# A change to a kernel

A Trainium2 kernel in raw Bass. Each change is traced through the code before it is run; then its result is given, and at the end why.

## The inputs

From the reference program:

~~~python
kernel_name = 'mk_decoder_postln_d1_seqx_r4_9d6765'
~~~

The reference program's inputs, by name, type and shape:

~~~text
x: float32 [16, 256, 256]
ctx_1024: float32 [16, 256, 256]
L0_attn_norm_w: float32 [256]
L0_attn_skip_w: float32 [512, 256]
L0_attn_in_w: float32 [512, 256]
L0_attn_conv_w: float32 [512, 1, 4]
L0_attn_conv_b: float32 [512]
L0_attn_Wd1: float32 [64, 512]
L0_attn_Wd2_w: float32 [512, 64]
L0_attn_Wd2_b: float32 [512]
L0_attn_WB: float32 [16, 512]
L0_attn_WC: float32 [16, 512]
L0_attn_A_log: float32 [512, 16]
L0_attn_W_D: float32 [512]
L0_attn_out_w: float32 [256, 512]
L0_xattn_Wq_w: float32 [256, 256]
L0_xattn_Wq_b: float32 [256]
L0_xattn_Wk_w: float32 [256, 256]
L0_xattn_Wk_b: float32 [256]
L0_xattn_Wv_w: float32 [256, 256]
L0_xattn_Wv_b: float32 [256]
L0_xattn_Wo_w: float32 [256, 256]
L0_xattn_Wo_b: float32 [256]
L0_ffn_gate_w: float32 [15, 256]
L0_ffn_fc1_w: float32 [15, 512, 256]
L0_ffn_fc1_b: float32 [15, 512]
L0_ffn_geglu_mult: float32 [15, 256]
L0_ffn_fc2_w: float32 [15, 256, 256]
L0_ffn_fc2_b: float32 [15, 256]
L0_ffn_s_fc1_w: float32 [1024, 256]
L0_ffn_s_fc1_b: float32 [1024]
L0_ffn_s_geglu_mult: float32 [512]
L0_ffn_s_fc2_w: float32 [256, 512]
L0_ffn_s_fc2_b: float32 [256]
~~~

## The kernel

This version passes the check below. Parts that the changes do not touch are left out, as marked.

~~~python
import numpy as np
import concourse.bass as bass
from concourse import mybir
from contextlib import ExitStack
F32 = mybir.dt.float32
BF16 = mybir.dt.bfloat16
ALU = mybir.AluOpType
ACT = mybir.ActivationFunctionType
AXX = mybir.AxisListType.X
P = 128
B, L, D = 16, 256, 256
T = B * L
TT = L // P
NT = T // P
DC = D // P
EI = 512
EC = EI // P
# ... lines 18 to 25 left out
ITERS = EC * NQ
# ... lines 27 to 34 left out
EPS = 1e-5
NE, TOPK, FE, FS = 15, 3, 256, 512
FEC, FSC = FE // P, FS // P
# ... lines 38 to 42 left out
HC = NH // DC
HG = 4
SCALE = DK ** -0.5
XW = D + 16
# ... lines 47 to 63 left out
def mamba_phase(nc, dram, X, ident, qk):
    with ExitStack() as ctx:
        def sb(name, shape, dt=F32):
            return ctx.enter_context(nc.sbuf_tensor(name, shape, dt))
# ... lines 68 to 73 left out
        w_db = sb("w_db", [P, EC, DD + NBC])
        w_d2 = sb("w_d2", [ZK, EI])
        w_out = sb("w_out", [P, EC, D])
        norm_w = sb("norm_w", [P, DC])
        conv_w = sb("conv_w", [P, EC, TAPS])
        conv_b = sb("conv_b", [P, EC])
        w_D = sb("w_D", [P, EC])
        a_log = sb("a_log", [P, EC, NQ, JB])
        a_neg = sb("a_neg", [P, EC, NQ, JB])
        conv_diag = sb("conv_diag", [P, EC, TAPS, P])
        d_diag = sb("d_diag", [P, EC, P])
# ... lines 85 to 94 left out
        xin = sb("xin", [P, EC, TAPS - 1 + L])
        skip_raw = sb("skip_raw", [P, EC, L])
        zcor = skip_raw
        u = [qk.common[0][:, 0, :, :], sb("u1", [P, EC, L])]
        skip = [qk.common[0][:, 1, :, :], sb("skip1", [P, EC, L])]
        db = sb("db", [ZK, L])
        zabs = sb("zabs", [P, EC, L])
        zexp = sb("zexp", [P, EC, L])
        zln = sb("zln", [P, EC, L])
# ... lines 104 to 110 left out
        inject = sb("inject", [P, RING, JB, L])
        h_pool = sb("h_pool", [P, 2, JB, L])
        hc = sb("hc", [P, HCS, JB, L])
        y_gated = sb("y_gated", [P, EC, L])
# ... lines 115 to 122 stand in the diff
        dup_dram = nc.dram_tensor("dup_rows", (B, 2, 2, P, 2 * L), F32, kind="Internal").ap()
        bc_dram = nc.dram_tensor("bc_rows", (B, MB, 2 * NQ * L), F32, kind="Internal").ap()
        x_first, x_next, x_in, w_first, w_loaded, w_last = (
            sem(n) for n in ("x_first", "x_next", "x_in", "w_first", "w_loaded", "w_last"))
# ... lines 127 to 130 left out
        f_xn, f_tr, f_xnT, f_in, f_xin, f_skip, f_skip_raw, f_conv, f_u = (
            sem("f_" + n) for n in ("xn", "tr", "xnT", "in", "xin", "skip", "skip_raw", "conv", "u"))
# ... lines 133 to 135 left out
        bc_read = [sem(f"bc_read{j}") for j in range(2)]
        delta_dup = [sem(f"delta_dup{j}") for j in range(2)]
        dx_dup = [sem(f"dx_dup{j}") for j in range(2)]
        s_decay, s_inject, s_h, s_hc, s_hc_pool, s_sum, s_sum_pool = (
# ... lines 140 to 147 stand in the diff
            return nq in POOL_HC[c]
        pool_upto = [0]
        for k in range(B * ITERS):
            pool_upto.append(pool_upto[-1] + by_pool(k))
# ... lines 152 to 168 left out
        def as_parts(rows):
            return rows.bitcast(BF16).rearrange("p q (x t) -> p (q x) t", t=L).rearrange("p (c a) t -> p c a t", a=PARTS)
# ... lines 171 to 176 left out
        bo, bo_rest = res[0:PARTS, 0, :], res[0:PARTS, 1, :]
        bo_hi = y_gated[0:PARTS, 0, 0:D // 2].bitcast(BF16)
# ... lines 179 to 183 left out
        def _(sp):
            x_t = dram["x"].rearrange("b (s p) d -> p (b s) d", p=P)
            sp.dma_start(X[:, FIRST, 0:D], x_t[:, FIRST, :]).then_inc(x_first, 16)
# ... lines 187 to 195 left out
            sp.dma_start(X[:, NEXT, 0:D], x_t[:, NEXT, :]).then_inc(x_next, 16)
            sp.wait_ge(w_loaded, 16 * W_LATER)
            for q in range(1, 4):
                part = slice(q * NT // 4, (q + 1) * NT // 4)
                sp.dma_start(X[:, part, 0:D], x_t[:, part, :]).then_inc(x_in, 16)
# ... lines 201 to 237 left out
            def spread_chunk(to, which, c, done):
                for m in range(MB):
                    sp.dma_start(to[m * EB:(m + 1) * EB, :, c, :],
# ... lines 241 to 275 left out
            def stack(to, c, of, order):
                of_v = of[0].rearrange("(h d) (c a t) -> d c h a t", d=DK, c=DC, a=PARTS)
                for i, part in enumerate(order):
                    sp.dma_start(to[i * DK:(i + 1) * DK, c * HC:(c + 1) * HC, :], of_v[:, c, :, part, :]
# ... lines 280 to 284 left out
            sp.wait_ge(out_done, B - 1)
# ... lines 286 to 299 left out
        def _(g):
# ... lines 301 to 340 left out
            def rope(to, value, other, cos, sin, done, n):
                nc.gpsimd.tensor_tensor(to, value, cos, ALU.mult)
                for c in range(DC):
                    last = nc.gpsimd.tensor_tensor(other[:, c, :], value[:, 1 - c, :], sin[:, c, :], ALU.mult)
                link(last)
                nc.gpsimd.tensor_tensor(to, to, other, ALU.add).then_inc(done, n)
# ... lines 347 to 368 left out
        def _(act):
# ... lines 370 to 376 left out
            def root(part, n):
# ... lines 378 to 380 left out
                nc.scalar.activation(nt2[:, part], nt2[:, part], ACT.Exp, scale=-0.5).then_inc(root_made, 1)
            def norm_x(b):
                if b >= 1:
                    act.wait_ge(f_tr, b)
                for s in range(TT):
                    t = b * TT + s
                    last = nc.scalar.activation(xn[:, s, :], X[:, t, 0:D], ACT.Copy, scale=rstd[:, t:t + 1])
                last.then_inc(f_xn, 1)
            def scale_xT(b):
                act.wait_ge(f_tr, b + 1)
                for c in range(DC):
                    last = nc.scalar.activation(xnT[:, c, :], ps_a[:, c, :], ACT.Copy, scale=norm_w[:, c:c + 1])
                last.then_inc(f_xnT, 1)
            def take_xin(b, hf):
                act.wait_ge(f_in, b * 2 + hf + 1)
                nc.scalar.activation(xin[:, hf * 2:hf * 2 + 2, TAPS - 1:], (ps_a if hf else ps_b)[:, :, :],
                                     ACT.Copy).then_inc(f_xin, 1)
            def take_skip(b, hf):
                act.wait_ge(f_skip, b * 2 + hf + 1)
                src = ps_h[0][:, hf * 2:hf * 2 + 2, :] if b == 0 else (ps_a if hf else ps_b)[:, :, :]
                nc.scalar.activation(skip_raw[:, hf * 2:hf * 2 + 2, :], src,
                                     ACT.Copy).then_inc(f_skip_raw, 1)
            def silus(b):
# ... lines 404 to 407 left out
                if b >= 2:
                    act.wait_ge(gated, (b - 1) * EC)
                for n, c in enumerate(CONV_ORDER):
                    if n % 2 == 0:
                        act.wait_ge(f_conv, b * 2 + n // 2 + 1)
                    nc.scalar.activation(u[q][:, c, :], (ps_b if c // 2 else ps_a)[:, c % 2, :], ACT.Silu,
                                         bias=conv_b[:, c:c + 1]).then_inc(f_u, 1)
# ... lines 415 to 417 left out
                nc.scalar.activation(skip[q][:, :, :], skip_raw[:, :, :], ACT.Silu).then_inc(f_u, 1)
# ... lines 419 to 421 left out
            def take_db(b):
# ... lines 423 to 425 left out
                nc.scalar.activation(db[0:DD + NBC, :], ps_a[0:DD + NBC, 0, :], ACT.Copy).then_inc(f_db_sb, 1)
            def softplus_exp(b, hf):
# ... lines 428 to 432 left out
                nc.scalar.activation(zabs[:, at, :], src[:, :, :], ACT.Abs, scale=2.0).then_inc(f_zabs, 1)
                act.wait_ge(f_zabs, n)
                nc.scalar.activation(zexp[:, at, :], zabs[:, at, :], ACT.Exp, scale=-1.0).then_inc(f_zexp, 1)
            def softplus_log(b, hf):
                at, n = slice(hf * 2, hf * 2 + 2), b * 2 + hf + 1
                act.wait_ge(f_zexp, n)
                nc.scalar.activation(zcor[:, at, :], zexp[:, at, :], ACT.Identity, bias=1.0).then_inc(f_zcor, 1)
                act.wait_ge(f_zcor, n * 2 - 1)
                nc.scalar.activation(zln[:, at, :], zcor[:, at, :], ACT.Ln).then_inc(f_zln, 1)
                nc.scalar.activation(zcor[:, at, :], zcor[:, at, :], ACT.Identity, scale=-1.0,
                                     bias=1.0).then_inc(f_zcor, 1)
            def take_delta(b, hf):
                n = b * 2 + hf
                act.wait_ge(f_sp, n + 1)
# ... lines 447 to 463 stand in the diff
                b, i = divmod(k, ITERS)
                c, nq = divmod(i, NQ)
                if k == 0:
                    act.wait_ge(delta_first, 16 * MB)
# ... lines 468 to 474 left out
                for j in range(JB):
                    last = nc.scalar.activation(ps_h[k % 2][:, j, :], delta_n[c // 2][:, j, c % 2, :], ACT.Exp,
                                                scale=a_neg[:, c, nq, j:j + 1])
                last.then_inc(s_decay, 1)
            def take_k(n):
                act.wait_ge(qk.p_k, n + 1)
                for c in range(DC):
                    last = nc.scalar.activation(k_rows[n][:, c, :], ps_h[1][:, n % 2 * DC + c, :], ACT.Identity,
                                                bias=qk.bk[:, c:c + 1])
                last.then_inc(qk.kb_made, 1)
            def take_turned_q(n):
                act.wait_ge(qk.p_tr, n + 1)
                act.wait_ge(f_skip, B * 2)
                nc.scalar.activation(q_turned[n], (ps_a, ps_b)[n][:, :, :], ACT.Copy).then_inc(f_xnT, 1)
            def take_q(n):
# ... lines 490 to 492 left out
                for c in range(DC):
                    last = nc.scalar.activation(q_rows[n][:, c, :], (ps_a, ps_b)[n][:, c, :], ACT.Identity,
                                                bias=qk.bq[:, c:c + 1], scale=SCALE)
# ... lines 496 to 527 left out
            for hf in range(2):
                take_skip(1, hf)
            act.wait_ge(rstd_made, 3)
            for k in range(B * ITERS):
# ... lines 532 to 537 stand in the diff
                    take_db(b + 1)
                if front and i in (5, 7):
                    softplus_exp(b + 1, (i - 5) // 2)
                if front and i == 8:
# ... lines 542 to 549 stand in the diff
                    norm_x(b + 2)
                if entry and i == 11:
                    scale_xT(b + 2)
                if entry and i in (12, 13):
# ... lines 554 to 567 stand in the diff
            def mean_square(part, n):
                chain = Chain(v, init_chain, n * 6, 3)
                v.wait_ge((x_first, x_next, x_in)[n], 16 * 3 if n == 2 else 16)
                for t in range(part.start, part.stop):
                    last = nc.vector.bn_stats(x_stats[:, t, :], X[:, t, 0:D])
# ... lines 573 to 578 left out
                nc.vector.scalar_tensor_tensor(ms[:, part], nt1[:, part], EPS, x_mv[:, part, 1],
                                               ALU.add, ALU.add).then_inc(ms_made, 1)
            def refine(part, n):
                v.wait_ge(root_made, roots_at(n) + 2)
                chain = Chain(v, init_chain, n * 6 + 3, 3)
                chain.link(nc.vector.tensor_tensor(nt1[:, part], nt2[:, part], nt2[:, part], ALU.mult))
                chain.link(nc.vector.tensor_tensor(nt1[:, part], nt1[:, part], ms[:, part], ALU.mult))
                chain.link(nc.vector.tensor_scalar(nt1[:, part], nt1[:, part], -0.5, 1.5, ALU.mult, ALU.add))
                chain.close()
# ... lines 588 to 593 stand in the diff
                for k in range(TAPS):
                    nc.vector.tensor_scalar(conv_diag[:, c, k, :], ident[:, :], conv_w[:, c, k:k + 1], None,
                                            ALU.mult)
                last = nc.vector.tensor_scalar(d_diag[:, c, :], ident[:, :], w_D[:, c:c + 1], None, ALU.mult)
# ... lines 598 to 603 left out
            def split_bo():
                chain = Chain(v, diag_made, A_MADE, BO_STEPS)
                chain.link(nc.vector.tensor_copy(bo_hi, bo))
                chain.link(nc.vector.tensor_scalar(bo_rest, bo_hi, ident[0:PARTS, 0:1], None, ALU.mult))
                for k in range(1, PARTS):
                    chain.link(nc.vector.tensor_tensor(bo, bo, bo_hi, ALU.subtract))
                    chain.link(nc.vector.tensor_copy(bo_hi, bo))
                    chain.link(nc.vector.scalar_tensor_tensor(bo_rest, bo_hi, ident[0:PARTS, k:k + 1], bo_rest,
                                                              ALU.mult, ALU.add))
# ... lines 613 to 618 left out
            def make_dx(b, hf):
# ... lines 620 to 623 left out
                v.wait_ge(f_u, b * (EC + 1) + EC)
                nc.vector.tensor_tensor(dx[:, :, :], (ps_b if hf else ps_a)[:, :, :], u[b % 2][:, at, :],
                                        ALU.mult).then_inc(f_dx, 1)
            def scan(k):
# ... lines 628 to 636 left out
                nc.vector.tensor_tensor_scan(
                    out.rearrange("p j t -> p (j t)"), ps_h[k % 2][:, :, :].rearrange("p j t -> p (j t)"),
                    inject[:, k % RING, :, :].rearrange("p j t -> p (j t)"), 0.0, ALU.mult,
                    ALU.add).then_inc(s_h, 1)
# ... lines 641 to 651 left out
            def gate(b, c):
                k = b * ITERS + c * NQ + NQ - 1
                v.wait_ge(s_sum, hc_count(k))
                v.wait_ge(s_sum_pool, pool_count(k))
                v.wait_ge(f_u, (b + 1) * (EC + 1))
                if b == 0 and c == 0:
# ... lines 658 to 707 stand in the diff
                chain.link(nc.vector.tensor_copy(part[:, :, 0, :], value))
                chain.link(nc.vector.tensor_tensor(value, value, part[:, :, 0, :], ALU.subtract))
                chain.link(nc.vector.tensor_copy(part[:, :, 1, :], value))
# ... lines 711 to 718 stand in the diff
                v.wait_ge(qk.kb_made, n + 1)
                split(k_rows[n], k_parts[n], 18 + 4 * n, qk.k_split)
            make_dx(0, 1)
            v.wait_ge(qk.kr_made, AHEAD)
            v.wait_ge(qk.p_k, AHEAD)
            for k in range(B * ITERS):
                b, i = divmod(k, ITERS)
                scan(k)
                if i % NQ == 2 and (i > 2 or b > 0):
# ... lines 728 to 736 stand in the diff
                    v.wait_ge(qk.got, 16 * K_LOADS)
                    nc.vector.tensor_scalar(qk.bq[:, :], qk.bq[:, :], SCALE, None, ALU.mult
                                            ).then_inc(diag_made, 1)
            gate(B - 1, EC - 1)
            v.wait_ge(qk.q_made, 1)
            v.wait_ge(s_inject, inject_count(B * ITERS - 1))
            v.wait_ge(s_hc, hc_count(B * ITERS - 1))
            for n in range(MADE):
# ... lines 745 to 753 stand in the diff
                pe.wait_ge(f_xn, b + 1)
                if b >= 1:
                    pe.wait_ge(f_delta, (b - 1) * 2 + 1)
                    pe.wait_ge(f_dx, (b - 1) * 2 + 1)
                for c in range(DC):
                    for s in range(TT):
                        last = nc.tensor.transpose(ps_a[:, c, s * P:(s + 1) * P], xn[:, s, c * P:(c + 1) * P],
                                                   ident[:, :])
# ... lines 762 to 789 left out
            def project_db(b):
                pe.wait_ge(f_u, b * (EC + 1) + EC)
                for k in range(EC):
                    last = nc.tensor.matmul(ps_a[0:DD + NBC, 0, :], w_db[:, k, :], u[b % 2][:, k, :],
                                            start=(k == 0), stop=(k == EC - 1))
# ... lines 795 to 802 left out
            def add_softplus(b, hf):
# ... lines 804 to 806 left out
                for w, part, made in ((half_ident, zabs, f_zabs), (ident, zexp, f_zexp), (ident, zln, f_zln)):
# ... lines 808 to 812 left out
                nc.tensor.matmul(dst[:, :, :], ident[:, :], zcor[:, at, :], start=False, stop=True,
                                 skip_group_check=True).then_inc(f_sp, 1)
            def add_input(b, c):
                n = b * EC + c
# ... lines 817 to 823 stand in the diff
            def add_state(b, c, nq, stop):
                k = b * ITERS + c * NQ + nq
                if by_pool(k):
                    n = pool_count(k)
# ... lines 828 to 833 left out
                for j in range(JB):
                    last = nc.tensor.matmul(ps_y[c % 2][j * EB:(j + 1) * EB, 0, :], sel[:, :], part[:, j, :],
                                            start=False, stop=stop)
                last.then_inc(done, 1)
            def sums(b, i):
# ... lines 839 to 845 left out
                if nq == 0:
                    b, c = (b, c - 1) if c else (b - 1, EC - 1)
                    if b >= 0:
                        two = 2 in POOL_HC[c]
                        add_state(b, c, 3, not two)
                        if two:
                            add_state(b, c, 2, True)
            def project_out(b):
# ... lines 854 to 862 stand in the diff
                if n >= 2:
                    pe.wait_ge(qk.kb_made, n - 1)
                for c in range(DC):
                    for k in range(DC):
# ... lines 867 to 869 left out
            def turn_q(n):
                pe.wait_ge(x_made, n + 1)
                pe.wait_ge(f_delta, B * 2)
                pe.wait_ge(f_dx, B * 2)
                for c in range(DC):
                    for s in range(TT):
                        last = nc.tensor.transpose((ps_a, ps_b)[n][:, c, s * P:(s + 1) * P],
                                                   X[:, n * TT + s, c * P:(c + 1) * P], ident[:, :])
# ... lines 878 to 886 left out
            for n in range(20):
                nc.tensor.transpose(ps_h[0][:, 0, 0:P], ident[:, :], ident[:, :])
# ... lines 889 to 896 left out
            for n in range(EC):
# ... lines 898 to 913 left out
            for k in range(B * ITERS):
                b, i = divmod(k, ITERS)
                front, entry, tail = b < B - 1, b < B - 2, b > 0
                if tail and i == 2:
# ... lines 918 to 944 left out
class FfnWeights:
    def __init__(self, nc, ctx):
        def sb(name, shape, dt=F32):
            return ctx.enter_context(nc.sbuf_tensor(name, shape, dt))
# ... lines 949 to 952 left out
        self.factor = sb("s_factor", [P, FSC])
# ... lines 954 to 959 left out
        def sb(name, shape, dt=F32):
            return ctx.enter_context(nc.sbuf_tensor(name, shape, dt))
# ... lines 962 to 967 left out
class SharedExpert:
    def __init__(self, nc, X, ident, ffn, xT, gate, act_T, ps_x, ps_u, ps_g, ps_y, signals):
        self.nc, self.X, self.ident, self.ffn = nc, X, ident, ffn
        self.xT, self.gate, self.act_T = xT, gate, act_T
        self.ps_x, self.ps_u, self.ps_g, self.ps_y = ps_x, ps_u, ps_g, ps_y
        (self.turned, self.xT_made, self.up_done, self.gate_done, self.gelu_made, self.acted,
         self.down_done, self.biased, self.x_made) = signals
    @staticmethod
    def signals(nc, ctx):
        return [ctx.enter_context(nc.semaphore("s_" + n)) for n in (
            "turned", "xT_made", "up_done", "gate_done", "gelu_made", "acted", "down_done", "biased", "x_made")]
    def rows(self, b):
        return self.X[:, b * TT:(b + 1) * TT, 0:D]
    def take_xT(self, act, b):
        act.wait_ge(self.turned, b + 1)
        self.nc.scalar.activation(self.xT[b % 2], self.ps_x[:, :, :], ACT.Copy).then_inc(self.xT_made, 1)
    def gelu(self, act, b):
# ... lines 985 to 987 left out
        for c in range(FSC):
            last = self.nc.scalar.activation(self.gate[:, c, :], self.ps_g[c], ACT.Gelu,
                                             bias=self.ffn.b_up[:, FSC + c:FSC + c + 1])
        last.then_inc(self.gelu_made, 1)
    def add_bias(self, v, b):
        v.wait_ge(self.turned, b + 1)
        self.nc.vector.tensor_tensor(self.rows(b), self.rows(b),
                                     self.ffn.b_down[:, :].unsqueeze(1).to_broadcast([P, TT, D]),
                                     ALU.add).then_inc(self.biased, 1)
    def gated_units(self, v, b):
# ... lines 998 to 1001 left out
        for c in range(FSC):
            last = self.nc.vector.scalar_tensor_tensor(self.act_T[:, c, :], self.ps_u[c],
                                                       self.ffn.b_up[:, c:c + 1], self.gate[:, c, :],
                                                       ALU.add, ALU.mult)
        last.then_inc(self.acted, 1)
    def add_to_x(self, v, b):
        v.wait_ge(self.down_done, b + 1)
        v.wait_ge(self.biased, b + 1)
        self.nc.vector.tensor_tensor(self.rows(b), self.ps_y[:, :, :], self.rows(b), ALU.add).then_inc(self.x_made, 1)
    def transposes(self, pe, b):
        if b >= 1:
            pe.wait_ge(self.xT_made, b)
        for c in range(DC):
            for s in range(TT):
                last = self.nc.tensor.transpose(self.ps_x[:, c, s * P:(s + 1) * P],
                                                self.X[:, b * TT + s, c * P:(c + 1) * P], self.ident[:, :])
# ... lines 1018 to 1033 left out
    def down(self, pe, b):
        pe.wait_ge(self.acted, b + 1)
        if b >= 1:
            pe.wait_ge(self.x_made, b)
        for s in range(TT):
            for k in range(FSC):
                last = self.nc.tensor.matmul(self.ps_y[:, s, :], self.act_T[:, k, s * P:(s + 1) * P],
# ... lines 1041 to 1043 left out
class QKFront:
    LINKS, LOADS = AHEAD + MADE, AHEAD + 9
    def __init__(self, nc, ctx):
        def sb(name, shape, dt=F32):
            return ctx.enter_context(nc.sbuf_tensor(name, shape, dt))
# ... lines 1049 to 1054 left out
        self.whole = sb("common", [P, 3, 2, EC, L])
# ... lines 1056 to 1066 left out
def attention_phase(nc, dram, X, ident, front, ffn, signals, table, slots_dram):
    with ExitStack() as ctx:
        def sb(name, shape, dt=F32):
            return ctx.enter_context(nc.sbuf_tensor(name, shape, dt))
# ... lines 1071 to 1098 left out
        res = sb("a_res", [P, TT, D])
        stats, mv, var = sb("a_stats", [P, TT, 6]), sb("a_mv", [P, TT, 2]), sb("a_var", [P, TT])
        ln_var, r0, r1, r2, r3 = (sb(n, [P, TT]) for n in ("a_ln_var", "a_r0", "a_r1", "a_r2", "a_r3"))
# ... lines 1102 to 1125 left out
        row_step, root_step, x2_made, logits_made = (
            sem("a_" + n) for n in ("row_step", "root_step", "x2_made", "logits_made"))
        ffn_in, down_in = sem("ffn_in"), sem("down_in")
        scaled, late_got = (sem("ffn_" + n) for n in ("scaled", "late_got"))
        route_in, route_step, counted, sent = (sem("r_" + n) for n in ("in", "step", "counted", "sent"))
# ... lines 1131 to 1133 left out
        shared = SharedExpert(nc, X, ident, ffn, [ctxT[j][:, :, :] for j in range(2)], gate, act_T, ps_s[0],
# ... lines 1135 to 1137 left out
        RES, STATS, MEAN, VAR, ROOT, NEWTON, INV, NORM = range(1, 9)
        def row(b, step):
            return b * NORM + step
        TOP, INDEX, CHOICE, HOT, MASK, CODED, CODE, PICKED, ROW, SLOTS = range(1, 11)
        def routed(b, step):
            return b * SLOTS + step
# ... lines 1144 to 1168 left out
        down_loads = ((ffn.factor[:, :], dram["s_mult"]),
# ... lines 1170 to 1173 left out
        def _(sp):
# ... lines 1175 to 1179 left out
            def save_parts(b, made, parts, to, saved):
                sp.wait_ge(made, b + 1)
                sp.dma_start(to[b], parts[:, :, :, :].rearrange("p c a t -> p (c a t)")).then_inc(saved, 16)
            def stack(b, c, to, of, saved, order):
# ... lines 1184 to 1187 left out
                for i, part in enumerate(order):
                    sp.dma_start(to[b % 2][i * DK:(i + 1) * DK, c * HC:(c + 1) * HC, :],
# ... lines 1190 to 1246 left out
        def _(g):
# ... lines 1248 to 1252 left out
            def k_rope(b):
# ... lines 1254 to 1261 left out
                nc.gpsimd.tensor_tensor(krope_a[:, :, :], krope_a[:, :, :], krope_b[:, :, :],
                                        ALU.add).then_inc(kr_made, 1)
            def split(value, parts, done):
                link(nc.gpsimd.tensor_copy(parts[0], value))
                link(nc.gpsimd.tensor_tensor(value, value, parts[0], ALU.subtract))
                link(nc.gpsimd.tensor_copy(parts[1], value))
                link(nc.gpsimd.tensor_tensor(value, value, parts[1], ALU.subtract))
                nc.gpsimd.tensor_copy(parts[2], value).then_inc(done, 1)
# ... lines 1270 to 1279 left out
            def split_max(b, c):
# ... lines 1281 to 1284 left out
                value = neg_max[:, b % 2, :, c * HC:(c + 1) * HC]
                parts = [n_parts[:, :, a, :] for a in range(PARTS)]
                link(nc.gpsimd.tensor_copy(parts[0], value))
                link(nc.gpsimd.tensor_tensor(n_rest[:, :, :], value, parts[0], ALU.subtract))
# ... lines 1289 to 1291 left out
            def scatter(b, j):
                if j == 0:
                    g.wait_ge(route_step, routed(b, SLOTS))
                for t in range(b * TT, (b + 1) * TT):
                    g.indirect_dma_start(
                        out=slots_dram, out_offset=bass.IndirectOffsetOnAxis(ap=slot_of[:, j, t:t + 1], axis=0),
                        in_=X[:, t, :], in_offset=None).then_inc(sent, 16)
# ... lines 1299 to 1328 left out
        def _(act):
# ... lines 1330 to 1336 left out
            def take_q(b):
# ... lines 1338 to 1340 left out
                for c in range(DC):
                    last = nc.scalar.activation(QT[:, c, :], ps_m[1][:, c, :], ACT.Identity,
                                                bias=bq[:, c:c + 1], scale=SCALE)
                last.then_inc(q_made, 1)
            def take_max(b, c):
# ... lines 1346 to 1349 left out
                nc.scalar.activation(nT[:, :], ps_m[1][0:PARTS * HC, 0, :], ACT.Copy).then_inc(n_made, 1)
            def layernorm_root(b):
                act.wait_ge(row_step, row(b, VAR))
                nc.scalar.activation(ln_var[:, :], var[:, :], ACT.Ln).then_inc(root_step, 1)
                act.wait_ge(root_step, b * 2 + 1)
                nc.scalar.activation(r0[:, :], ln_var[:, :], ACT.Exp, scale=-0.5).then_inc(root_step, 1)
            def take_x2T(b):
# ... lines 1357 to 1359 left out
                nc.scalar.activation(x2T[:, :, :], ps_m[0][:, :, :], ACT.Copy).then_inc(x2_made, 1)
            def take_logits(b):
                act.wait_ge(p_l, b + 1)
                nc.scalar.activation(table.logits[:, b * TT:(b + 1) * TT, 0:NE], ps_m[1][:, :, 0:NE],
                                     ACT.Copy).then_inc(logits_made, 1)
            def take_mask(b):
# ... lines 1366 to 1368 left out
                nc.scalar.activation(mask[:, :, :], mask_f[:, :, :], ACT.Copy).then_inc(logits_made, 1)
            def take_k(b):
# ... lines 1371 to 1373 left out
                for c in range(DC):
                    last = nc.scalar.activation(kb[:, c, :], ps_m[0][:, c, :], ACT.Identity, bias=bk[:, c:c + 1])
# ... lines 1376 to 1384 left out
            def scale_rows(rows, factor):
                return nc.scalar.activation(rows, rows, ACT.Copy, scale=factor)
            def scale_shared(c):
                if c == 0:
                    act.wait_ge(down_in, 16 * len(down_loads))
                last = scale_rows(ffn.down[:, c, :], ffn.factor[:, c:c + 1])
# ... lines 1391 to 1399 left out
            for b in range(0, B):
                for h in range(NH):
# ... lines 1402 to 1407 left out
                    if b >= SCALES and pieces and h in (0, 5, 7, 9):
                        step, at = pieces.pop(0)
                        step(*at)
# ... lines 1411 to 1425 left out
                    if real(b - 1) and h == 13:
                        layernorm_root(b - 1)
# ... lines 1428 to 1432 left out
            layernorm_root(B - 1)
# ... lines 1434 to 1451 left out
        def _(v):
            def set_pads():
                nc.vector.tensor_copy(ident_bf[:, :], ident[:, :]).then_inc(pads_set, 1)
                nc.vector.memset(ones_bf[:, :], 1.0).then_inc(pads_set, 1)
                nc.vector.memset(X[:, :, D + NE:XW], 0.0).then_inc(pads_set, 1)
            q_chain = Chain(v, pads_set, PADS, 4)
            def split_q(b, step):
                if step == 0:
# ... lines 1460 to 1462 left out
                if step < PARTS - 1:
                    q_chain.link(nc.vector.tensor_copy(q_parts[:, :, step, :], QT[:, :, :]))
                    q_chain.link(nc.vector.tensor_tensor(QT[:, :, :], QT[:, :, :], q_parts[:, :, step, :], ALU.subtract))
                else:
                    q_chain.close()
                    nc.vector.tensor_copy(q_parts[:, :, step, :], QT[:, :, :]).then_inc(q_split, 1)
# ... lines 1469 to 1483 left out
            def add_rope(b):
                v.wait_ge(roped, b * 2 + 1)
                nc.vector.tensor_tensor(rope_a[:, :, :], rope_a[:, :, :], rope_b[:, :, :], ALU.add).then_inc(roped, 1)
            def take_v(b):
# ... lines 1488 to 1490 left out
                for s in range(TT):
                    last = nc.vector.tensor_tensor(
                        V[b % 2][:, s, :, 0:DK], ps_m[0][:, s, :].rearrange("p (h d) -> p h d", h=NH),
                        bv[:, :].rearrange("p (h d) -> p h d", h=NH), ALU.add)
# ... lines 1495 to 1519 left out
            def residual(b):
                v.wait_ge(p_w, b + 1)
                if b >= 1:
                    v.wait_ge(row_step, row(b - 1, NORM))
                nc.vector.tensor_tensor(res[:, :, :], X[:, b * TT:(b + 1) * TT, 0:D], ps_m[0][:, :, :],
                                        ALU.add).then_inc(row_step, 1)
            def row_stats(b):
                v.wait_ge(row_step, row(b, RES))
                for s in range(TT):
                    last = nc.vector.bn_stats(stats[:, s, :], res[:, s, :])
                last.then_inc(row_step, 1)
            def row_mean(b):
                v.wait_ge(row_step, row(b, STATS))
                for s in range(TT):
                    last = nc.vector.bn_aggr(mv[:, s, :], stats[:, s, :])
                last.then_inc(row_step, 1)
            def row_var(b):
                v.wait_ge(row_step, row(b, MEAN))
                for s in range(TT):
                    last = nc.vector.tensor_scalar(var[:, s:s + 1], mv[:, s, 1:2], EPS, None, ALU.add)
                last.then_inc(row_step, 1)
            def square_root(b):
                v.wait_ge(root_step, b * 2 + 2)
                for s in range(TT):
                    last = nc.vector.tensor_scalar(r1[:, s:s + 1], var[:, s:s + 1], r0[:, s:s + 1], r0[:, s:s + 1],
                                                   ALU.mult, ALU.mult)
                last.then_inc(row_step, 1)
            def newton(b):
                v.wait_ge(row_step, row(b, ROOT))
                for s in range(TT):
                    last = nc.vector.tensor_scalar(r3[:, s:s + 1], r1[:, s:s + 1], -0.5, 1.5, ALU.mult, ALU.add)
                last.then_inc(row_step, 1)
            def row_scale(b):
                v.wait_ge(row_step, row(b, NEWTON))
                for s in range(TT):
                    last = nc.vector.tensor_scalar(r2[:, s:s + 1], r3[:, s:s + 1], r0[:, s:s + 1], None, ALU.mult)
                last.then_inc(row_step, 1)
            def normalize_x(b):
                v.wait_ge(row_step, row(b, INV))
                for s in range(TT):
                    last = nc.vector.tensor_scalar(X[:, b * TT + s, 0:D], res[:, s, :], mv[:, s, 0:1], r2[:, s:s + 1],
# ... lines 1561 to 1578 left out
            def of_expert(values):
# ... lines 1580 to 1586 left out
            def make_mask(b):
# ... lines 1588 to 1590 left out
                nc.vector.tensor_reduce(mask_f[:, :, :], hot[:, :, :, :].rearrange("p s j e -> p s e j"), AXX,
                                        ALU.add).then_inc(route_step, 1)
# ... lines 1593 to 1596 left out
            def finish_code(b):
                v.wait_ge(route_step, routed(b, CODED))
                nc.vector.tensor_reduce(X[:, b * TT:(b + 1) * TT, D:D + NE],
                                        coded[:, :, :, :].rearrange("p s j e -> p s e j"), AXX,
                                        ALU.add).then_inc(route_step, 1)
# ... lines 1602 to 1606 left out
            def sum_slots(b):
                v.wait_ge(route_step, routed(b, PICKED))
                nc.vector.tensor_reduce(slot_f[:, :, :].rearrange("p j s -> p s j"), picked[:, :, :, :], AXX,
                                        ALU.add).then_inc(route_step, 1)
# ... lines 1611 to 1733 left out
            v.wait_ge(row_step, row(B - 1, NORM))
            v.wait_ge(route_step, routed(B - 1, SLOTS))
        @block.tensor
        def _(pe):
# ... lines 1738 to 1814 left out
            def turn_x2(b):
                pe.wait_ge(row_step, row(b, NORM))
# ... lines 1817 to 1842 left out
            for b in range(ROUNDS.start, B):
                for h in range(NH):
# ... lines 1845 to 1890 left out
                    if b >= 0 and real(b + 1) and h == 10:
                        if real(b - 1):
                            pe.wait_ge(row_step, row(b - 1, RES))
# ... lines 1894 to 1904 left out
                    if real(b - 2) and h == 13:
                        if real(b + 1):
                            pe.wait_ge(v_made, b + 2)
                        elif real(b - 1):
                            pe.wait_ge(row_step, row(b - 1, RES))
# ... lines 1910 to 1948 left out
            pe.wait_ge(row_step, row(B - 1, RES))
# ... lines 1950 to 1976 left out
def feed_forward_phase(nc, dram, X, ident, front, ffn, signals, table, weights, lane, slots_dram, y_dram, out):
    with ExitStack() as ctx:
        def sb(name, shape, dt=F32):
            return ctx.enter_context(nc.sbuf_tensor(name, shape, dt))
# ... lines 1981 to 1991 left out
        rows = arena[:, 0:NT * TOPK * D].rearrange("p (t j d) -> p t j d", t=NT, j=TOPK)
# ... lines 1993 to 2012 left out
        rows_of, n_tiles, tile_end, skip, past, jump = (
# ... lines 2014 to 2020 left out
        stats = moments[:, 0:6, :].rearrange("p k t -> p (k t)").rearrange("p (t k) -> p t k", k=6)
        mv = moments[:, 6:8, :].rearrange("p k t -> p (k t)").rearrange("p (t k) -> p t k", k=2)
        var, root, r0, r1, r2, shift = (moments[:, 8 + j, :] for j in range(6))
# ... lines 2024 to 2027 left out
        ps_y = [ps_yy[j][:, 0, :] for j in range(2)]
# ... lines 2029 to 2063 left out
        def _(sp):
# ... lines 2065 to 2072 left out
            def step(i, j):
                t = i * R + j
                sp.wait_ge(e_hid, t + AHEAD + 1)
                sp.wait_ge(e_rows, t + AHEAD + 1)
                load_x(t + R + AHEAD, j + AHEAD)
# ... lines 2078 to 2102 left out
            for a, z in GROUPS:
                sp.wait_ge(normed, z)
                sp.dma_start(o[:, a:z, :], X[:, a:z, 0:D]).then_inc(stored, 16)
# ... lines 2106 to 2132 left out
        def _(act):
            def take_x(t, j):
                act.wait_ge(e_tr, t + 1)
                nc.scalar.activation(xT[j % 2], ps_x[j % 2], ACT.Copy).then_inc(e_xT, 1)
# ... lines 2137 to 2139 left out
            def take_a(t, j):
                act.wait_ge(e_ta, t + 1)
                nc.scalar.activation(aT[j % 2], ps_a[j % 2], ACT.Copy).then_inc(e_aT, 1)
            def step(i, j):
                t = i * R + j
                act.wait_ge(e_h, t + 2)
                take_x(t + 3, j + 3)
                act.wait_ge(e_yp, t + 1)
                take_a(t + 1, j + 1)
                gelu(t + 2, j + 2)
            def take_root(i):
                a, z = GROUPS[i]
                act.wait_ge(var_made, i + 1)
                nc.scalar.activation(root[:, a:z], var[:, a:z], ACT.Sqrt).then_inc(root_made, 1)
            def normalise(i):
                a, z = GROUPS[i]
                act.wait_ge(scale_made, i + 1)
                for t in range(a, z):
                    nc.scalar.activation(X[:, t, 0:D], X[:, t, 0:D], ACT.Identity, scale=r2[:, t:t + 1],
                                         bias=shift[:, t:t + 1]).then_inc(normed, 1)
# ... lines 2160 to 2205 left out
        def _(v):
            chain = Chain(v, chain_s, 0, 14 + 6 * len(GROUPS))
            def make_tables():
# ... lines 2209 to 2223 left out
                nc.vector.tensor_tensor(of_lane[:, 1:2], of_lane[:, 1:2], lane[:, 0:1], ALU.add).then_inc(table_step, 1)
# ... lines 2225 to 2239 left out
            def take_h(t, j):
                e = expert(v, t)
                v.wait_ge(e_h, t + 1)
                nc.vector.tensor_tensor(hid[j % 2].unsqueeze(1), ps_h[j % 2].unsqueeze(1), b1[:, bass.ds(e, 1), :],
                                        ALU.add).then_inc(e_hid, 1)
# ... lines 2245 to 2247 left out
            def take_y(i, j):
# ... lines 2249 to 2253 left out
                nc.vector.tensor_tensor(y[j][:, :, :], ps_y[j % 2].unsqueeze(1), b2[:, bass.ds(e, 1), :],
                                        ALU.add).then_inc(e_y, 1)
            def step(i, j):
                t = i * R + j
                take_h(t + 2, j + 2)
                take_y(i, j)
                multiply(t + 2, j + 2)
            mixed_at, added = {}, set()
            def combine(b):
                v.wait_ge(rows_got[b * TT // PER], 16)
                if b in added:
                    v.wait_ge(shared.x_made, b + 1)
                elif b >= half:
                    v.wait_ge(shared.biased, b + 1)
                elif b >= EARLY:
                    v.wait_ge(shared.x_made, b + 1)
                base = len(mixed_at) * TT * TOPK
                for j in range(TOPK):
                    for s in range(TT):
# ... lines 2273 to 2275 left out
                        nc.vector.scalar_tensor_tensor(
                            X[:, t, 0:D], rows[:, t, j, :], weights[:, t, j:j + 1], X[:, t, 0:D],
                            ALU.mult, ALU.add).then_inc(mixed, 1)
                mixed_at[b] = base + TT * TOPK
            def settle(b):
                v.wait_ge(mixed, mixed_at[b])
                if b >= half:
                    v.wait_ge(shared.x_made, b + 1)
                for s in range(TT):
                    t = b * TT + s
                    nc.vector.bn_stats(stats[:, t, :], X[:, t, 0:D]).then_inc(settled, 1)
            def variance(i):
# ... lines 2288 to 2292 left out
                nc.vector.tensor_scalar(var[:, a:z], mv[:, a:z, 1], EPS, None, ALU.add).then_inc(var_made, 1)
# ... lines 2294 to 2377 left out
        def _(pe):
# ... lines 2379 to 2403 left out
            def step(i, j):
                t = i * R + j
                turn_x(t + 3, i + (j + 3) // R, (j + 3) % R)
                up(t + 2, j + 2)
                turn_a(t + 1, j + 1)
                down(t, j)
# ... lines 2410 to 2453 left out
def load_consts(nc, dram, ident):
    with nc.semaphore("ident_in") as got, nc.Block() as block:
        @block.sync
        def _(sp):
            sp.dma_start(ident[:, :], dram["ident"]).then_inc(got, 16)
            sp.wait_ge(got, 16)
def build(nc, dram, out):
# ... lines 2461 to 2463 left out
    with ExitStack() as ctx:
        def sb(name, shape, dt=F32):
            return ctx.enter_context(nc.sbuf_tensor(name, shape, dt))
        ident = sb("ident", [P, P])
        X = sb("X", [P, NT, XW])
# ... lines 2469 to 2522 left out
    arrays.update(fill=fill, spare_rows=spare)
# ... lines 2524 to 2531 left out
~~~

## The check

Each version is built for the chip and then run in the instruction-level simulator with its race detector on. The run must end, and the outputs must be finite and agree with the reference within bounds. A version can fail by a data race, a semaphore race, a deadlock, NaN or inf, wrong values, a read of memory that it has not written, or a refusal by the build. The simulator fills memory that was never written with NaN and refuses most reads of bytes that still belong to an earlier tile.

## Change 1, to the kernel above

~~~diff
--- before.py
+++ after.py
@@ -115,8 +115,9 @@
         res = sb("res", [P, TT, D])
         stats = sb("stats", [P, TT, 6])
         mv = sb("mv", [P, TT, 2])
-        var, ln_var, r0, r1, r2, shift = (sb(n, [P, TT]) for n in ("var", "ln_var", "r0", "r1", "r2", "shift"))
-        r3 = sb("r3", [P, TT])
+        var, ln_var, r0, vr, vrr, half_off, r2, minus_mean, shift = (
+            sb(n, [P, TT]) for n in ("var", "ln_var", "r0", "vr", "vrr", "half_off", "r2", "minus_mean", "shift"))
+        ln_eps, one_half = sb("ln_eps", [P, 1]), sb("one_half", [P, 1])
         ps_h = [ps(f"ps_h{j}", [P, JB, L]) for j in range(2)]
         ps_y = [ps(f"ps_y{j}", [P, 2, L]) for j in range(2)]
         ps_a, ps_b = ps("ps_a", [P, 2, L]), ps("ps_b", [P, 2, L])
@@ -140,8 +141,11 @@
             sem("s_" + n) for n in ("decay", "inject", "h", "hc", "hc_pool", "sum", "sum_pool"))
         gated, out_done, row_step, root_step, x_made = (
             sem("t_" + n) for n in ("gated", "out", "row_step", "root_step", "x"))
-        RES, STATS, MEAN, VAR, ROOT, NEWTON, INV, SHIFT = range(1, 9)
+        STATS, MEAN = range(1, 3)
+        RES, VAR, LOG, ROOT, VR, VRR, OFF, INV, SHIFT = range(1, 10)
         def row(b, step):
+            return b * MEAN + step
+        def norm(b, step):
             return b * SHIFT + step
         def by_pool(k):
             c, nq = divmod(k % ITERS, NQ)
@@ -447,17 +451,50 @@
                 if n >= 1:
                     act.wait_ge(delta_saved, 16 * n)
                 nc.scalar.activation(delta[:, :, 1:], (ps_b if hf else ps_a)[:, :, 1:], ACT.Copy).then_inc(f_delta, 1)
-            def layernorm_root(b):
-                act.wait_ge(row_step, row(b, VAR))
+            def take_res(b):
+                act.wait_ge(out_done, b + 1)
+                if b >= 1:
+                    act.wait_ge(x_made, b)
+                nc.scalar.activation(res[:, :, :], ps_y[1][:, :, :], ACT.Copy).then_inc(root_step, 1)
+            def row_var(b):
+                act.wait_ge(row_step, row(b, MEAN))
+                nc.scalar.activation(minus_mean[:, :], mv[:, :, 0], ACT.Copy, scale=-1.0)
+                nc.scalar.activation(var[:, :], mv[:, :, 1], ACT.Identity, bias=ln_eps[:, :]).then_inc(root_step, 1)
+            def row_log(b):
+                act.wait_ge(root_step, norm(b, VAR))
                 nc.scalar.activation(ln_var[:, :], var[:, :], ACT.Ln).then_inc(root_step, 1)
-                act.wait_ge(root_step, b * 2 + 1)
+            def row_root(b):
+                act.wait_ge(root_step, norm(b, LOG))
                 nc.scalar.activation(r0[:, :], ln_var[:, :], ACT.Exp, scale=-0.5).then_inc(root_step, 1)
+            def by_rows(b, before, to, value, factor):
+                act.wait_ge(root_step, norm(b, before))
+                for s in range(TT):
+                    last = nc.scalar.activation(to[:, s:s + 1], value[:, s:s + 1], ACT.Copy, scale=factor[:, s:s + 1])
+                last.then_inc(root_step, 1)
+            def row_vr(b):
+                by_rows(b, ROOT, vr, var, r0)
+            def row_vrr(b):
+                by_rows(b, VR, vrr, vr, r0)
+            def row_off(b):
+                act.wait_ge(root_step, norm(b, VRR))
+                nc.scalar.activation(half_off[:, :], vrr[:, :], ACT.Identity, scale=-0.5,
+                                     bias=one_half[:, :]).then_inc(root_step, 1)
+            def row_scale(b):
+                act.wait_ge(root_step, norm(b, OFF))
+                for s in range(TT):
+                    last = nc.scalar.activation(r2[:, s:s + 1], half_off[:, s:s + 1], ACT.Identity,
+                                                scale=r0[:, s:s + 1], bias=r0[:, s:s + 1])
+                last.then_inc(root_step, 1)
+            def row_shift(b):
+                by_rows(b, INV, shift, minus_mean, r2)
             def normalize(b):
-                act.wait_ge(row_step, row(b, SHIFT))
+                act.wait_ge(root_step, norm(b, SHIFT))
                 for s in range(TT):
                     last = nc.scalar.activation(X[:, b * TT + s, 0:D], res[:, s, :], ACT.Identity,
                                                 scale=r2[:, s:s + 1], bias=shift[:, s:s + 1])
                 last.then_inc(x_made, 1)
+            rows = {4: take_res, 7: row_var, 8: row_log, 9: row_root, 10: row_vr, 11: row_vrr, 12: row_off,
+                    13: row_scale, 14: row_shift, 15: normalize}
             def make_decay(k):
                 if k >= B * ITERS:
                     return
@@ -532,6 +569,8 @@
                 b, i = divmod(k, ITERS)
                 front, entry, tail = b < B - 1, b < B - 2, b > 0
                 make_decay(k + 2)
+                if tail and i in rows:
+                    rows[i](b - 1)
                 if front and i == 2:
                     silus(b + 1)
                 if front and i == 4:
@@ -542,8 +581,6 @@
                     take_delta(b + 1, 0)
                 if front and i in (6, 8):
                     softplus_log(b + 1, (i - 6) // 2)
-                if tail and i == 7:
-                    layernorm_root(b - 1)
                 if front and i == 10:
                     take_delta(b + 1, 1)
                 if entry and i == 9:
@@ -554,14 +591,12 @@
                     take_xin(b + 2, i - 12)
                 if entry and i in (14, 15):
                     take_skip(b + 2, i - 14)
-                if tail and i == 13:
-                    normalize(b - 1)
                 if b == B - 1 and i in (9, 10):
                     take_turned_q(i - 9)
             for n in range(MADE):
                 take_q(n)
-            layernorm_root(B - 1)
-            normalize(B - 1)
+            for step in rows.values():
+                step(B - 1)
             act.wait_ge(x_made, B)
         @block.vector
         def _(v):
@@ -588,6 +623,8 @@
                 nc.vector.tensor_tensor(rstd[:, part], nt1[:, part], nt2[:, part], ALU.mult).then_inc(rstd_made, 1)
             mean_square(FIRST, 0)
             refine(FIRST, 0)
+            nc.vector.memset(ln_eps[:, :], EPS / 4.0)
+            nc.vector.memset(one_half[:, :], 0.5)
             nc.vector.tensor_scalar(half_ident[:, :], ident[:, :], 0.5, None, ALU.mult)
             v.wait_ge(w_first, 16 * W_FIRST)
             for c in range(EC):
@@ -658,50 +695,19 @@
                     v.wait_ge(qk.k_saved, 16 * AHEAD)
                 if b >= 1:
                     v.wait_ge(out_done, b)
-                nc.vector.tensor_tensor(y_gated[:, c, :], ps_y[c % 2][:, 0, :], skip[b % 2][:, c, :],
-                                        ALU.mult).then_inc(gated, 1)
-            def residual(b):
+                nc.vector.scalar_tensor_tensor(y_gated[:, c, :], ps_y[c % 2][:, 0, :], 0.5, skip[b % 2][:, c, :],
+                                               ALU.mult, ALU.mult).then_inc(gated, 1)
+            def row_stats(b):
                 v.wait_ge(out_done, b + 1)
-                if b >= 1:
-                    v.wait_ge(x_made, b)
-                nc.vector.scalar_tensor_tensor(res[:, :, :], X[:, b * TT:(b + 1) * TT, 0:D], 2.0, ps_y[1][:, :, :],
-                                               ALU.mult, ALU.add).then_inc(row_step, 1)
-            def row_stats(b):
-                v.wait_ge(row_step, row(b, RES))
                 for s in range(TT):
-                    last = nc.vector.bn_stats(stats[:, s, :], res[:, s, :])
+                    last = nc.vector.bn_stats(stats[:, s, :], ps_y[1][:, s, :])
                 last.then_inc(row_step, 1)
             def row_mean(b):
                 v.wait_ge(row_step, row(b, STATS))
+                if b >= 1:
+                    v.wait_ge(root_step, norm(b - 1, VAR))
                 for s in range(TT):
                     last = nc.vector.bn_aggr(mv[:, s, :], stats[:, s, :])
-                last.then_inc(row_step, 1)
-            def row_var(b):
-                v.wait_ge(row_step, row(b, MEAN))
-                for s in range(TT):
-                    last = nc.vector.tensor_scalar(var[:, s:s + 1], mv[:, s, 1:2], EPS, None, ALU.add)
-                last.then_inc(row_step, 1)
-            def square_root(b):
-                v.wait_ge(root_step, b * 2 + 2)
-                for s in range(TT):
-                    last = nc.vector.tensor_scalar(r1[:, s:s + 1], var[:, s:s + 1], r0[:, s:s + 1], r0[:, s:s + 1],
-                                                   ALU.mult, ALU.mult)
-                last.then_inc(row_step, 1)
-            def newton(b):
-                v.wait_ge(row_step, row(b, ROOT))
-                for s in range(TT):
-                    last = nc.vector.tensor_scalar(r3[:, s:s + 1], r1[:, s:s + 1], -0.5, 1.5, ALU.mult, ALU.add)
-                last.then_inc(row_step, 1)
-            def row_scale(b):
-                v.wait_ge(row_step, row(b, NEWTON))
-                for s in range(TT):
-                    last = nc.vector.tensor_scalar(r2[:, s:s + 1], r3[:, s:s + 1], r0[:, s:s + 1], None, ALU.mult)
-                last.then_inc(row_step, 1)
-            def row_shift(b):
-                v.wait_ge(row_step, row(b, INV))
-                for s in range(TT):
-                    last = nc.vector.tensor_scalar(shift[:, s:s + 1], mv[:, s, 0:1], r2[:, s:s + 1], -1.0,
-                                                   ALU.mult, ALU.mult)
                 last.then_inc(row_step, 1)
             def split(value, part, base, done):
                 chain = Chain(v, init_chain, base, 4)
@@ -711,8 +717,6 @@
                 chain.link(nc.vector.tensor_tensor(value, value, part[:, :, 1, :], ALU.subtract))
                 chain.close()
                 nc.vector.tensor_copy(part[:, :, 2, :], value).then_inc(done, 1)
-            rows = {4: (residual, row_stats), 5: (row_mean,), 6: (row_var,), 10: (square_root,), 11: (newton,),
-                    12: (row_scale,), 13: (row_shift,)}
             make_dx(0, 0)
             refine(REST, 2)
             for n in range(AHEAD):
@@ -728,9 +732,10 @@
                     gate(b if i > 2 else b - 1, i // NQ - 1 if i > 2 else EC - 1)
                 if not by_pool(k):
                     weigh(k)
-                if b > 0:
-                    for step in rows.get(i, ()):
-                        step(b - 1)
+                if b > 0 and i == 4:
+                    row_stats(b - 1)
+                if b > 0 and i == 5:
+                    row_mean(b - 1)
                 if b < B - 1 and i in (9, 11):
                     make_dx(b + 1, (i - 9) // 2)
                 if b == 0 and i == 15:
@@ -745,9 +750,8 @@
                 if n:
                     v.wait_ge(qk.q_made, n + 1)
                 split(q_rows[n], q_parts[n], 18 + 4 * (AHEAD + n), qk.q_split)
-            for steps in rows.values():
-                for step in steps:
-                    step(B - 1)
+            row_stats(B - 1)
+            row_mean(B - 1)
         @block.tensor
         def _(pe):
             def transposes(b):
@@ -817,7 +821,8 @@
                 if n >= 2:
                     pe.wait_ge(gated, n - 1)
                 if c == 1 and b >= 1:
-                    pe.wait_ge(row_step, row(b - 1, RES))
+                    pe.wait_ge(row_step, row(b - 1, STATS))
+                    pe.wait_ge(root_step, norm(b - 1, RES))
                 for j in range(JB):
                     nc.tensor.matmul(ps_y[c % 2][j * EB:(j + 1) * EB, 0, :], d_diag[:, c, j * EB:(j + 1) * EB],
                                      u[b % 2][:, c, :], start=True, stop=False)
@@ -854,9 +859,10 @@
                 pe.wait_ge(w_last, 16)
                 pe.wait_ge(gated, (b + 1) * EC)
                 for s in range(TT):
+                    nc.tensor.matmul(ps_y[1][:, s, :], ident[:, :], X[:, b * TT + s, 0:D], start=True, stop=False)
                     for k in range(EC):
                         last = nc.tensor.matmul(ps_y[1][:, s, :], y_gated[:, k, s * P:(s + 1) * P], w_out[:, k, :],
-                                                start=(k == 0), stop=(k == EC - 1))
+                                                start=False, stop=(k == EC - 1))
                 last.then_inc(out_done, 1)
             def project_k(n):
                 pe.wait_ge(qk.kr_made, n + 1)
~~~

### Trace

1. Hunks in order.
- 115: the SBUF tiles `vr, vrr, half_off, minus_mean, ln_eps, one_half` are added, and `r1, r3` are dropped.
- 140: `row(b, step)` becomes `b*2+step` on `row_step`; the new `norm(b, step)` is `b*9+step` on `root_step`.
- 447: ScalarE gains `take_res` (reads `ps_y[1]`, writes `res`) and the whole normalisation chain. `normalize` now waits on `root_step`.
- 532, 542, 554: the chain is scheduled at i = 4, 7..15 for batch b-1 and again at the tail for B-1; the old calls go.
- 588: VectorE memsets `ln_eps` to EPS/4 and `one_half` to 0.5.
- 658: `gate` multiplies by 0.5, `residual` is removed, `row_stats` reads `ps_y[1]` directly, and `row_mean` gains a wait on `root_step`.
- 711, 728, 745: the VectorE schedule keeps only `row_stats` (i=4) and `row_mean` (i=5).
- 817: `add_input` for c=1 waits on both readers of `ps_y[1]`.
- 854: `project_out` seeds each s with an identity matmul of X, `start=True`.

2. Arithmetic. The old residual was `2X + y`, normalised with EPS. The new value is `X + 0.5*y`, since `y_gated` is halved and `project_out` is linear in it. That is half the old value, its variance is a quarter, and EPS/4 keeps the ratio.
The Newton step: `half_off = -0.5*vrr + 0.5` and `r2 = half_off*r0 + r0 = r0*(1.5 - 0.5*var*r0*r0)`, equal to the old `r3*r0`. `shift = minus_mean*r2` matches too.
Whether `project_out` or a left-out line adds an output bias that needs halving cannot be seen; the printed loop has none. The printed values agree.

3. Accumulation flags in `project_out`. `ps_y[1]` is `[P, 2, L]` fp32: 2*256*4 = 2048 bytes per partition, the size of one bank; the allocator `ps` is left out.
For s=0 the identity matmul starts the group on columns 0..255, then k=0..3 accumulate and k=3 stops. For s=1, `start=True` clears the bank's written-bits. The Trainium skill, "PSUM — Partial Sum Buffer", states that this clears bits and not data, and the s=0 group is already finished. The s=0 sums survive.
The new X read is ordered before `normalize(b)` overwrites those rows: `out_done` b+1, then `take_res`, then the `root_step` chain up to `norm(b, SHIFT)`.

4. Semaphore counts. `root_step` increments per batch: `take_res`, `row_var`, `row_log`, `row_root`, `row_vr`, `row_vrr`, `row_off`, `row_scale`, `row_shift`. That is 9, equal to SHIFT. For b=0 the values run 1..9 and `normalize(0)` waits 9; for b=7 they run 64..72; for b=15, 136..144.
`row_step` gets 2 per batch, both from VectorE: `row(0, STATS)`=1, `row(0, MEAN)`=2, `row(15, MEAN)`=32. Each semaphore has a single incrementing engine, so no wait can be met by a foreign increment.

5. Is there a cycle? Take batch 0, handled in round b=1.
- ScalarE at i=4: `take_res(0)` waits `out_done>=1`. The PE loop shows `if tail and i == 2:`, but its body is left out.
- VectorE waited on the same `out_done` value at i=4 in the old `residual`, and ScalarE has already issued `make_decay(k + 2)` before its wait.
- PE `add_input(1, 1)` waits `row_step>=1` and `root_step>=1`, both produced at i=4 with `out_done` as their only need.
- ScalarE `row_var(0)` at i=7 waits `row_step>=2`, produced by VectorE at i=5.
- VectorE `row_mean(1)` waits `root_step>=norm(0, VAR)=2`, produced a round earlier.
No printed wait points forward in a circle.

6. The two new readers of `ps_y[1]`.
ScalarE: `act.wait_ge(out_done, b + 1)` followed by `nc.scalar.activation(res[:, :, :], ps_y[1][:, :, :], ACT.Copy)`.
VectorE: `v.wait_ge(out_done, b + 1)` followed by `nc.vector.bn_stats(stats[:, s, :], ps_y[1][:, s, :])` for s=0,1.
Does anything order one against the other? For batch 0, `take_res(0)` has only `out_done>=1`; the `x_made` wait is skipped at b=0. `row_stats(0)` also has only `out_done>=1`. It does not wait on `root_step>=norm(0, RES)`, and `take_res` does not wait on `row_step>=row(0, STATS)`.
An indirect order would need VectorE at i=4 to wait on something ScalarE produces after `take_res`. `scan(k)` consumes decay k, which ScalarE made two trips earlier; its waits are left out. In the other direction, ScalarE's `make_decay(k + 2)` reuses `ps_h[k % 2]` and can wait for `scan(k)` or `weigh(k)`, which precede `row_stats` in the same trip. Neither link separates the two reads.
At the tail, `take_res(15)` and `row_stats(15)` both wait `out_done>=16`; the `x_made>=15` wait belongs to the previous batch.
Both reads cover all 128 partitions and the same 2048 bytes, and one increment releases both. The same PSUM page of the Trainium skill states that two different engines on one bank and quadrant collide, a ScalarE read against a VectorE read included. The old code had a single reader of the projection there, `residual`. This is an unordered bank conflict, first at round b=1, i=4, and once per batch afterwards.

7. Same-engine hazards on ScalarE.
- `minus_mean` is written without an increment, directly before the `var` write that carries `then_inc(root_step, 1)`. ScalarE's queue is strict FIFO by that page, and `row_shift` waits `norm(b, INV)`, six increments later.
- `res` rewrite: `take_res(b)` waits `x_made>=b`, which covers the read in `normalize(b-1)`.
- `mv` rewrite: `row_mean(b)` waits `norm(b-1, VAR)`, raised by the second of the two `mv` readers.
- `stats` rewrite: `row_stats(b)` lost the chain through `residual`. The old path ran `x_made` b back to `row_step`. Now `out_done` b+1 follows `gated`, which VectorE raises after `row_mean(b-1)` in its own queue, so an order exists through PE.

8. The new constants. `ln_eps` and `one_half` are memset with no increment. Later VectorE increments reach ScalarE, for example `row_step>=2` in `row_var(0)`, long after those memsets in VectorE's in-order queue. Both are written before their first read.

9. Operand legality. `Copy` with a `[P,1]` pointer scale already appears in `norm_x`, and `Identity` with pointer scale and bias in `normalize`. `scalar_tensor_tensor` in `gate` takes one PSUM tensor input, and `bn_stats` one, within the limit of one per VectorE instruction. The identity matmul writes 256 fp32 columns, under 512. SBUF grows by some tens of bytes per partition, so no sum is formed.

10. Weighing. The arithmetic, the flags and the counts hold, and no cycle shows in the printed waits. The fault found is in step 6: ScalarE and VectorE read the bank of `ps_y[1]` with no ordering edge on any schedule, starting with batch 0. The unincremented writes of steps 7 and 8 are lesser possibilities of the same class and come later. The forecast is a data race in the form of a PSUM bank conflict.

Verdict before the run: it fails with a data race (chance of passing: 17 in 100).

### Result

The version failed with a data race.

~~~text
PsumBankConflict: PSUM bank conflict (core 0): Activation READ(ps_y1) and the earlier DVE READ(ps_y1) both use PSUM bank 5, partitions 0-31, and nothing orders them: the earlier instruction is DVE instruction #171 and engine Activation is only synchronized with DVE instructions through #169.
Prior Instruction I-4303 : DVE BNStats out=[dt.float32@stats_set+6:[[12, 128], [1, 6]]] in=[dt.float32@ps_y1_set+256:[[512, 128], [1, 256]]]  update:S[t_row_step]++1
Current Instruction I-1612 : ACT Activation wait:S[t_out]>=1 out=[dt.float32@res_set:[[512, 128], [1, 512]]] in=[dt.float32@ps_y1_set:[[512, 128], [1, 512]], 0, 1, 0] func=ActivationFunctionType.Copy  update:S[t_root_step]++1
~~~

## Trying a fix

Step 6 found this fault. I-1612 is `take_res(0)`, waiting only `t_out` >= 1; I-4303 is the s=1 `bn_stats` of `row_stats(0)`, DVE #171, on bank 5, while Activation is synchronized only through #169. A repair needs one edge between these readers.

~~~diff
--- before.py
+++ after.py
@@ -700,4 +700,5 @@
             def row_stats(b):
                 v.wait_ge(out_done, b + 1)
+                v.wait_ge(root_step, norm(b, RES))
                 for s in range(TT):
                     last = nc.vector.bn_stats(stats[:, s, :], ps_y[1][:, s, :])
~~~

The added wait needs `root_step` at `b * 9 + 1`, the increment on `take_res(b)` itself, so `bn_stats` starts after ScalarE's read in every batch and at the tail. The new risk is a cycle. `take_res` is preceded by `make_decay(k + 2)`, which likely waits at most for `scan(k)` or `weigh(k)`, already issued; `row_var` follows both reads, so later increments are ordered. Left-out waits and a hidden second fault remain, but passing is likely. Chance of passing: 86 in 100.

The patched version passed the check.

The run confirms that the edge on `norm(b, RES)` closes the conflict and that no cycle arises; the patched version was not run on a chip. It is a cure. It gives up the overlap of `take_res` and `row_stats`, which the bank forbids. A wait in `take_res` for `row(b, STATS)` is another place to mend, untested. The forecast's limit on the waits of `make_decay` was a guess at left-out lines.

## Why change 1 failed

The rule stands in the Trainium skill, "PSUM — Partial Sum Buffer": two engines on one bank and quadrant at once collide, read against read included. In the passing kernel `residual` was the only reader of the projection in `ps_y[1]`, and `row_stats` read its result from `res` in SBUF. A chip is harmed whenever the reads overlap: the page reports status 1004 and mostly wrong data for colliding readers (not run here).

The trace in hindsight. Step 6 decided it, and the single bank that step 3 inferred from size holds. Steps 2 (output bias), 3 (`ps`), 5 (body under `i == 2`) and 6 (waits of `scan` and `make_decay`) rested on left-out lines. The patched version leaves the arithmetic, the `start=True` seeding and the unincremented writes of `minus_mean`, `ln_eps` and `one_half` unchanged, and it passed, so those doubts of steps 2, 3, 7 and 8 close for the simulator, not for the chip.

To carry over. When a change gives one bank and quadrant of PSUM readers on both ScalarE and VectorE, check that a chain of waits orders one read after the other, directly or through another engine; a shared wait on the matmul's semaphore does not order them against each other, and two such reads collide when they overlap.
